# A change to a kernel

A Trainium2 kernel in Tile for eight cores. Each change is traced through the code before it is run; then its result is given, and at the end why.

## The reference

~~~python
import numpy as np
import jax
import jax.numpy as jnp
def _softmax(x, axis=-1):
    return jax.nn.softmax(x, axis=axis)
def _gelu(x):
    return jax.nn.gelu(x, approximate=True)
def _silu(x):
    return jax.nn.silu(x)
def _sigmoid(x):
    return jax.nn.sigmoid(x)
def _layernorm(x, axis=-1, eps=1e-05):
    m = jnp.mean(x, axis=axis, keepdims=True)
    v = jnp.var(x, axis=axis, keepdims=True)
    return (x - m) / jnp.sqrt(v + eps)
def _scatter_add(tgt, idx, src, axis=0):
    return tgt.at[idx].add(src)
def _segment_sum(src, seg, n):
    return jax.ops.segment_sum(src, seg, n)
kernel_name = 'mk_cond_resid_d1_seqx_r4_ac04f9'
def setup_float32(seed: int=0):
    np.random.seed(seed)
    _w = jnp.asarray
    def _rec_inputs():
        import jax
        import jax.numpy as jnp
        _rk = jax.random.key(0)
        x = -0.0003929 + 0.9999 * jax.random.normal(jax.random.fold_in(_rk, 1), (32, 64, 1024), jnp.float32)
        _lenS = 64 - jax.random.randint(jax.random.fold_in(_rk, 7), (32,), 0, max(1, 64 // 4) + 1, jnp.int32)
        _lenS2 = 64 - jax.random.randint(jax.random.fold_in(_rk, 8), (32,), 0, max(1, 64 // 4) + 1, jnp.int32)
        cond_512 = 0.00782532 + 1.00527 * jax.random.normal(jax.random.fold_in(_rk, 11), (32, 128), jnp.float32)
        return (x, cond_512)
    x, cond_512 = _rec_inputs()
    def _L0_cond_setup():
        import jax, jax.numpy as jnp
        from jax import lax
        import numpy as np
        CIN, COUT, K, STYLE_DIM = (64, 64, 3, 128)
        N_LAYERS = 4
        TYPES = ('same', 'upsample', 'same', 'downsample')
        SCALE = 1.0 / float(np.sqrt(CIN * K ** 2))
        EPS = 1e-08
        _BK = np.array([1.0, 3.0, 3.0, 1.0], dtype=np.float32)
        BLUR_K = _BK / _BK.sum()
        def _blur(x, kern, pad):
            B, C, _ = x.shape
            xp = jnp.pad(x, ((0, 0), (0, 0), (pad[0], pad[1])))
            w = jnp.broadcast_to(kern.astype(x.dtype)[None, None, :], (C, 1, kern.shape[0]))
            return lax.conv_general_dilated(xp, w, (1,), 'VALID', feature_group_count=C, dimension_numbers=('NCH', 'OIH', 'NCH'))
        def _conv_same(x, w):
            p = (K - 1) // 2
            return lax.conv_general_dilated(x[None], w, (1,), [(p, p)], dimension_numbers=('NCH', 'OIH', 'NCH'))[0]
        def _conv_down(x, w):
            return lax.conv_general_dilated(x[None], w, (2,), 'VALID', dimension_numbers=('NCH', 'OIH', 'NCH'))[0]
        def _conv_up(x, w_t):
            return lax.conv_transpose(x[None], w_t, (2,), 'VALID', dimension_numbers=('NCH', 'IOH', 'NCH'), transpose_kernel=True)[0]
        def _layer(x, style, w, b, mw, mb, typ):
            s = style @ mw.T + mb
            weight = SCALE * w * s[:, None, :, None]
            demod = lax.rsqrt(jnp.sum(weight * weight, axis=(2, 3)) + EPS)
            weight = weight * demod[:, :, None, None]
            blur_k = jnp.asarray(BLUR_K)
            if typ == 'same':
                out = jax.vmap(_conv_same)(x, weight) + b[None, :, None]
            elif typ == 'upsample':
                out = jax.vmap(_conv_up)(x, weight.transpose(0, 2, 1, 3)) + b[None, :, None]
                out = _blur(out, 2.0 * blur_k, (1, 1))
            elif typ == 'downsample':
                xb = _blur(x, blur_k, (2, 2))
                out = jax.vmap(_conv_down)(xb, weight) + b[None, :, None]
            else:
                raise NotImplementedError(typ)
            return out
        key = jax.random.key(0)
        ks = jax.random.split(key, 6)
        B, L = (16, 1024)
        return {'x': jax.random.normal(ks[0], (B, CIN, L), dtype=jnp.float32), 'style': jax.random.normal(ks[1], (B, STYLE_DIM), dtype=jnp.float32), 'weights': jax.random.normal(ks[2], (N_LAYERS, COUT, CIN, K), dtype=jnp.float32), 'biases': jax.random.normal(ks[3], (N_LAYERS, COUT), dtype=jnp.float32) * 0.1, 'mod_w': jax.random.normal(ks[4], (N_LAYERS, CIN, STYLE_DIM), dtype=jnp.float32) / np.sqrt(STYLE_DIM), 'mod_b': 1.0 + 0.1 * jax.random.normal(ks[5], (N_LAYERS, CIN), dtype=jnp.float32)}
    _L0_cond_all = _L0_cond_setup()
    _L0_cond_in = {k: v for k, v in _L0_cond_all.items() if k in ('weights', 'biases', 'mod_w', 'mod_b')}
    del _L0_cond_all
    return {'x': x, 'cond_512': cond_512, 'L0_cond_weights': _L0_cond_in['weights'], 'L0_cond_biases': _L0_cond_in['biases'], 'L0_cond_mod_w': _L0_cond_in['mod_w'], 'L0_cond_mod_b': _L0_cond_in['mod_b']}
def reference_float32(x, cond_512, L0_cond_weights, L0_cond_biases, L0_cond_mod_w, L0_cond_mod_b):
    import jax
    import jax.numpy as jnp
    def _L0_cond_ref(x, style, weights, biases, mod_w, mod_b):
        import jax, jax.numpy as jnp
        from jax import lax
        import numpy as np
        CIN, COUT, K, STYLE_DIM = (64, 64, 3, 128)
        N_LAYERS = 4
        TYPES = ('same', 'upsample', 'same', 'downsample')
        SCALE = 1.0 / float(np.sqrt(CIN * K ** 2))
        EPS = 1e-08
        _BK = np.array([1.0, 3.0, 3.0, 1.0], dtype=np.float32)
        BLUR_K = _BK / _BK.sum()
        def _blur(x, kern, pad):
            B, C, _ = x.shape
            xp = jnp.pad(x, ((0, 0), (0, 0), (pad[0], pad[1])))
            w = jnp.broadcast_to(kern.astype(x.dtype)[None, None, :], (C, 1, kern.shape[0]))
            return lax.conv_general_dilated(xp, w, (1,), 'VALID', feature_group_count=C, dimension_numbers=('NCH', 'OIH', 'NCH'))
        def _conv_same(x, w):
            p = (K - 1) // 2
            return lax.conv_general_dilated(x[None], w, (1,), [(p, p)], dimension_numbers=('NCH', 'OIH', 'NCH'))[0]
        def _conv_down(x, w):
            return lax.conv_general_dilated(x[None], w, (2,), 'VALID', dimension_numbers=('NCH', 'OIH', 'NCH'))[0]
        def _conv_up(x, w_t):
            return lax.conv_transpose(x[None], w_t, (2,), 'VALID', dimension_numbers=('NCH', 'IOH', 'NCH'), transpose_kernel=True)[0]
        def _layer(x, style, w, b, mw, mb, typ):
            s = style @ mw.T + mb
            weight = SCALE * w * s[:, None, :, None]
            demod = lax.rsqrt(jnp.sum(weight * weight, axis=(2, 3)) + EPS)
            weight = weight * demod[:, :, None, None]
            blur_k = jnp.asarray(BLUR_K)
            if typ == 'same':
                out = jax.vmap(_conv_same)(x, weight) + b[None, :, None]
            elif typ == 'upsample':
                out = jax.vmap(_conv_up)(x, weight.transpose(0, 2, 1, 3)) + b[None, :, None]
                out = _blur(out, 2.0 * blur_k, (1, 1))
            elif typ == 'downsample':
                xb = _blur(x, blur_k, (2, 2))
                out = jax.vmap(_conv_down)(xb, weight) + b[None, :, None]
            else:
                raise NotImplementedError(typ)
            return out
        out = x
        for i, typ in enumerate(TYPES):
            out = _layer(out, style, weights[i], biases[i], mod_w[i], mod_b[i], typ)
        return out
    x = x + _L0_cond_ref(x, cond_512, L0_cond_weights, L0_cond_biases, L0_cond_mod_w, L0_cond_mod_b)
    return x
_drawn_inputs = setup_float32
def setup_float32(seed=0):
    import zlib
    import numpy as np
    out = dict(_drawn_inputs(seed))
    spreads = {}
    factors = {}
    for name, (base, spread) in spreads.items():
        noise = np.random.default_rng([zlib.crc32(name.encode()), seed]).standard_normal(out[name].shape)
        drawn = base * np.exp(spread * noise) if base else spread * noise
        out[name] = jnp.asarray(drawn.astype(out[name].dtype))
    for name, factor in factors.items():
        out[name] = (out[name] * factor).astype(out[name].dtype)
    return out
def setup_inputs():
    return {k: jnp.asarray(v).astype(jnp.bfloat16) for k, v in setup_float32(0).items()}
def reference(**inputs):
    out = reference_float32(**{k: v.astype(jnp.float32) for k, v in inputs.items()})
    return jax.tree.map(lambda v: v.astype(jnp.bfloat16), out)
~~~

## The kernel

This version passes the check below. Lines that stand in the diff are not repeated here, as marked.

~~~python
import concourse.bass as bass
from concourse import mybir
from concourse.libnrt import (
    PhysicalAddress,
    get_dma_mask_from_physical,
    logical_to_physical_core_id,
)
F32 = mybir.dt.float32
# ... lines 9 to 20 stand in the diff
def kernel(tc, ins, outs):
    nc = tc.nc
    x, style = ins["x"], ins["cond_512"]
    w, bias = ins["L0_cond_weights"], ins["L0_cond_biases"]
    mw, mb = ins["L0_cond_mod_w"], ins["L0_cond_mod_b"]
# ... lines 26 to 169 stand in the diff
                    for c in range(2):
                        pe.matmul(
# ... lines 172 to 326 stand in the diff
~~~

## The check

Each version is built for the chip and then run in the instruction-level simulator with its race detector on. The run must end, and the outputs must be finite and agree with the reference within bounds. A version can fail by a data race, a semaphore race, a deadlock, NaN or inf, wrong values, a read of memory that it has not written, or a refusal by the build. The simulator fills memory that was never written with NaN and refuses most reads of bytes that still belong to an earlier tile. Tile gives a tile its slot at its first write; tiles of one tag take their slots in the order in which the code first writes them, while other ready work may be reordered; a deadlock over slots is found when the kernel is built. The race detector takes semaphore waits and drains, with what follows from them, as order. Queue order serves between TensorE's matmuls and transposes, except in the row-tile case below; on another engine it does not order a compute instruction's write after an earlier compute instruction's read, whatever the distance. It also counts as data races, when nothing orders them, two engines on one PSUM bank and 32-partition quadrant, reads included; two matmuls from different row tiles of one tiling mode into one bank and quadrant; and two Pool instructions in which different Q7 cores both read or both write the same 16 partitions, the cores being counted from each operand's start partition. A wait on an engine's compute instruction covers its earlier compute instructions. Most reads of SBUF or PSUM bytes last written under another tensor's name are refused, padding included.

## Change 1, to the kernel above

~~~diff
--- before.py
+++ after.py
@@ -9,12 +9,14 @@
 BF16 = mybir.dt.bfloat16
 ACT = mybir.ActivationFunctionType
 OP = mybir.AluOpType
-POOL = mybir.EngineType.Pool
+E = mybir.EngineType
 L = 1024
-CH = 512
-NCH = L // CH
+PAD = 3
 EPS = 1e-8 * 64 * 9
 CK = [1.0, 6.0, 15.0, 20.0, 15.0, 6.0, 1.0]
+CHUNKS = [(256, 256, 1, 0), (512, 256, 1, 0), (0, 256, 2, 768)]
+PIECES = [(252, 516), (0, 252), (516, 1024)]
+GROUPS = [(1, 4), (4, 8)]
 def input_shard_spec():
     ax = ("core_a", "core_b", "hbm")
     return {"x": (ax, None, None), "cond_512": (ax, None)}
@@ -26,144 +28,173 @@
     out = outs[0]
     pe, dve, act, pool = nc.tensor, nc.vector, nc.scalar, nc.gpsimd
     H = (slice(0, 64), slice(64, 128))
-    pid = nc.sync.partition_id()
     with tc.sbuf_pool(name="sb", bufs=1) as sb, tc.psum_pool(name="ps", bufs=1) as ps:
-        big = [0]
-        def bank(shape):
-            big[0] += 1
-            return ps.tile(shape, F32, name=f"bk{big[0]}", tag="bank", bufs=7)
-        mw_sb = sb.tile([128, 2, 128], BF16, name="mw_sb")
-        w_sb = sb.tile([128, 4, 192], BF16, name="w_sb")
-        st_sb = sb.tile([4, 128], BF16, name="st_sb")
-        mbb_sb = sb.tile([8, 64], BF16, name="mbb_sb")
-        X = sb.tile([128, 2, L], BF16, name="X")
+        n_bank = [0]
+        def bank(shape, tag="bank", bufs=5):
+            n_bank[0] += 1
+            return ps.tile(shape, F32, name=f"bk{n_bank[0]}", tag=tag, bufs=bufs)
+        edge_bank = lambda shape: bank(shape, "edge", 2)
+        T = lambda shape, dt, name: sb.tile(shape, dt, name=name)
+        zero = T([128, 64], BF16, "zero")
+        STY = T([128, 128], BF16, "STY")
+        MB = T([128, 64], BF16, "MB")
+        BI = T([128, 64], BF16, "BI")
+        warm = T([128, 1], F32, "warm")
+        eps = T([128, 1], F32, "eps")
+        mw_sb = T([128, 2, 128], BF16, "mw_sb")
+        w_sb = T([128, 4, 192], BF16, "w_sb")
+        X = T([128, 2, L], BF16, "X")
+        ident = T([128, 128], BF16, "ident")
+        CI = T([64, 7, 64], BF16, "CI")
+        Y = T([128, 2, L + 2 * PAD], BF16, "Y")
+        Z = T([128, 2, 20], F32, "Z")
+        Y2 = T([128, 2, 16], BF16, "Y2")
+        Y3 = T([128, 2, 16], F32, "Y3")
+        csz = [wd * ns for _, wd, ns, _ in CHUNKS]
+        Rcv = [T([128, 7, 2, c], BF16, f"rcv{j}") for j, c in enumerate(csz)]
+        O = [T([128, 2, c], BF16, f"O{j}") for j, c in enumerate(csz)]
+        styT = T([128, 2, 2, 2], BF16, "styT")
+        sty8 = styT[:].rearrange("p h a t -> p (h a t)")
+        mwT = T([128, 4, 64], BF16, "mwT")
+        WT = T([128, 4, 3, 64], BF16, "WT")
+        SQ = T([64, 4, 3, 64], BF16, "SQ")
+        s2q = T([64, 4, 8], BF16, "s2q")
+        s16 = T([128, 4, 4], F32, "s16")
+        sq = T([128, 4, 8], F32, "sq")
+        d16 = T([128, 4, 8], F32, "d16")
+        mbT = T([128, 4], F32, "mbT")
+        W1s = T([128, 2, 3, 64], BF16, "W1s")
+        W4s = T([128, 3, 64], F32, "W4s")
+        B0 = T([128, 2, 3, 64], BF16, "B0")
+        V = T([128, 2, 5, 64], BF16, "V")
+        W2c = T([128, 9, 64], BF16, "W2c")
+        G = T([128, 2, 7, 64], BF16, "G")
+        e23 = T([128, 2], F32, "e23")
+        dd = T([128, 2], F32, "dd")
+        db = T([128, 2], F32, "db")
+        sc2 = T([128, 2, 2], F32, "sc2")
+        sv = T([64, 8], BF16, "sv")
+        v3 = T([64, 8], F32, "v3")
+        v3b = T([64, 8], BF16, "v3b")
+        bt = T([128, 2], F32, "bt")
+        btt = T([128, 2], F32, "btt")
+        XB = T([128, 2, L], F32, "XB")
+        XE = T([128, 2, 2, 2], F32, "XE")
+        XBe = T([128, 2, 2, 5], BF16, "XBe")
         wv = w[:, :, :, :].rearrange("l o c k -> o l (c k)")
         xv = x[:, :, :].rearrange("(t h) c l -> t (h c) l", h=2)
-        nc.sync.dma_start(out=mw_sb[:], in_=mw[:, :, :].rearrange("(a b) c s -> (b c) a s", b=2))
-        nc.scalar.dma_start(out=w_sb[0:64], in_=wv)
-        nc.gpsimd.dma_start(out=st_sb[:], in_=style[:, :])
-        nc.sync.dma_start(out=mbb_sb[0:4], in_=mb[:, :])
-        nc.scalar.dma_start(out=mbb_sb[4:8], in_=bias[:, :])
-        nc.sync.dma_start(out=X[:, 0], in_=xv[0])
-        nc.scalar.dma_start(out=X[:, 1], in_=xv[1])
-        nc.sync.dma_start(out=w_sb[64:128, 1:3], in_=wv[:, 1:3])
-        ident = sb.tile([128, 128], BF16, name="ident")
-        pool.memset(ident[:], 0.0)
-        pool.affine_select(
-            out=ident[:], in_=ident[:], compare_op=OP.not_equal, fill=1.0,
-            base=0, pattern=[[-1, 128]], channel_multiplier=1,
-        )
-        CI = sb.tile([64, 7, 64], BF16, name="CI")
-        for k in range(7):
-            dve.tensor_scalar(CI[:, k], ident[0:64, 0:64], CK[k] / 32.0, None, op0=OP.mult)
-        eps = sb.tile([128, 1], F32, name="eps")
-        dve.memset(eps[:], EPS)
-        warm = sb.tile([128, 1], F32, name="warm")
-        act.activation(warm[:], eps[:], ACT.Sqrt)
-        Rcv = [[sb.tile([128, 2, CH], BF16, name=f"rcv{j}_{s}") for s in range(7)] for j in range(NCH)]
-        O = [sb.tile([128, 2, CH], BF16, name=f"O{j}") for j in range(NCH)]
+        wk = lambda rows, l, k: w_sb[rows, l].rearrange("p (c k) -> p k c", k=3)[:, k]
+        flat = lambda ap: ap.rearrange("p a b c -> p (a b c)")
+        def bc(ap, n):
+            return ap.unsqueeze(2).to_broadcast([ap.shape[0], 2, n])
         with tc.collective(
-            replica_groups=[list(range(8))],
-            shared_outs=[r[:] for rj in Rcv for r in rj],
-            sems=7 * NCH,
-        ) as cc:
-            p_st = bank([128, 512])
-            stv = p_st[:, 0:8].rearrange("p (a h t) -> p a h t", a=2, h=2)
-            pe.matmul(stv[:, 0], st_sb[:], ident[0:4, 0:4], start=True, stop=True)
-            pe.matmul(stv[:, 1], st_sb[:], ident[0:4, 0:4].rearrange("p (t h) -> p h t", t=2), start=True, stop=True)
-            styT = sb.tile([128, 2, 2, 2], BF16, name="styT")
-            dve.tensor_copy(styT[:].rearrange("p h a t -> p a h t"), stv)
-            p_mb = bank([128, 512])
+            replica_groups=[list(range(8))], shared_outs=[r[:] for r in Rcv], sems=7 * len(CHUNKS)
+        ) as cc, tc.manual_schedule(engines={E.PE, E.DVE, E.Activation, E.Pool, E.SP}):
+            S = bank([128, 512], "small", 1)
+            psv = S[:, 0:32].rearrange("p (l n) -> p l n", l=4)
+            p_mb = S[:, 32:36]
+            p_st = S[:, 40:48].rearrange("p (a h t) -> p a h t", a=2, h=2)
+            pdv = S[:, 64:96].rearrange("p (l n) -> p l n", l=4)
+            p_b = S[:, 96:104]
+            p_b2 = S[:, 104:106]
             def mm2(dst, lhsT, rhs, **kw):
                 for c in range(2):
                     pe.matmul(dst[H[c]], lhsT, rhs, **kw)
-            mm2(p_mb[:, 0:8], (mbb_sb[:]), ident[0:8, 0:8], start=True, stop=True)
-            mbT = sb.tile([128, 8], F32, name="mbT")
-            dve.tensor_copy(mbT[:], p_mb[:, 0:8])
+            def fill(n, cols):
+                for _ in range(n):
+                    mm2(S[:, 256 : 256 + cols], zero[:], zero[:, 0:1].to_broadcast([128, cols]), start=True, stop=True)
+            dve.memset(zero[:], 0.0)
+            dve.memset(STY[:], 0.0)
+            dve.memset(eps[:], EPS)
+            dve.memset(MB[:], 0.0)
+            dve.memset(BI[:], 0.0)
+            nc.sync.dma_start(out=STY[0:4], in_=style[:, :])
+            nc.scalar.dma_start(
+                out=mw_sb[:], in_=mw[:, :, :].rearrange("l c s -> (l c) s").rearrange("(p a) s -> p a s", a=2)
+            )
+            act.activation(warm[:], zero[:, 0:1], ACT.Sqrt)
+            nc.sync.dma_start(out=w_sb[0:64], in_=wv)
+            nc.scalar.dma_start(out=X[:, 0], in_=xv[0])
+            nc.sync.dma_start(out=MB[0:4], in_=mb[:, :])
+            nc.scalar.dma_start(out=BI[0:4], in_=bias[:, :])
+            nc.sync.dma_start(out=X[:, 1], in_=xv[1])
+            pool.memset(ident[:], 0.0)
+            pool.affine_select(
+                out=ident[:], in_=ident[:], compare_op=OP.not_equal, fill=1.0,
+                base=0, pattern=[[-1, 128]], channel_multiplier=1,
+            )
+            nc.gpsimd.dma_start(out=w_sb[64:128, 1:3], in_=wv[:, 1:3])
+            for ap in (Z[:], Y2[:], Y3[:], Y[:, :, 0:PAD], Y[:, :, L + PAD :]):
+                pool.memset(ap, 0.0)
+            for k in range(7):
+                dve.tensor_scalar(CI[:, k], ident[0:64, 0:64], CK[k] / 32.0, None, op0=OP.mult)
+            fill(8, 256)
+            pe.matmul(p_st[:, 0], STY[:], ident[:, 0:4], start=True, stop=True)
+            pe.matmul(p_st[:, 1], STY[:], ident[:, 0:4].rearrange("p (t h) -> p h t", t=2), start=True, stop=True)
+            dve.tensor_copy(styT[:].rearrange("p h a t -> p a h t"), p_st)
             p_mw = bank([128, 2, 128])
             for a in range(2):
                 pe.matmul(p_mw[:, a], mw_sb[:, a], ident[:], start=True, stop=True)
-            mwT = sb.tile([128, 4, 64], BF16, name="mwT")
-            act.copy(mwT[:], p_mw[:].rearrange("p a (b c) -> p (a b) c", b=2))
-            wk = lambda rows, l, k: w_sb[rows, l].rearrange("p (c k) -> p k c", k=3)[:, k]
-            WT = sb.tile([128, 4, 3, 64], BF16, name="WT")
-            SQ = sb.tile([64, 4, 3, 64], BF16, name="SQ")
-            p_wt = {}
-            for lp in (2, 0):
-                p_wt[lp] = bank([128, 2, 3, 64])
-                for l in (lp, lp + 1):
-                    for k in range(3):
-                        mm2(p_wt[lp][:, l - lp, k], (wk(H[0], l, k)), ident[0:64, 0:64], start=True, stop=True)
-            p_s = bank([128, 4, 8])
+            mwv = mwT[:].rearrange("p l c -> p (l c)").rearrange("p (q a) -> p a q", a=2)
+            dve.tensor_copy(mwv[:, :, 64:128], p_mw[:, :, 64:128])
+            act.copy(mwv[:, :, 0:64], p_mw[:, :, 0:64])
+            p_w23 = bank([128, 2, 3, 64])
+            p_w01 = bank([128, 2, 3, 64])
+            p_wt = {0: p_w01[:, 0], 1: p_w01[:, 1], 2: p_w23[:, 0], 3: p_w23[:, 1]}
+            for l in (2, 3, 0, 1):
+                for k in range(3):
+                    mm2(p_wt[l][:, k], wk(H[0], l, k), ident[0:64, 0:64], start=True, stop=True)
+            act.activation(SQ[:, 2], p_wt[2][0:64], ACT.Square)
+            dve.tensor_copy(WT[:, 3], p_wt[3])
             for l in range(4):
-                mm2(p_s[:, l], (mwT[:, l]), styT[:].rearrange("p h a t -> p (h a t)"), start=True, stop=True)
-            for lp in (2, 0):
-                act.activation(SQ[:, lp : lp + 2], p_wt[lp][0:64], ACT.Square)
-                dve.tensor_copy(WT[:, lp : lp + 2], p_wt[lp][:])
-            s_all = sb.tile([128, 4, 8], F32, name="s_all")
-            dve.tensor_tensor(s_all[:], p_s[:], mbT[:, 0:4].unsqueeze(2).to_broadcast([128, 4, 8]), op=OP.add)
-            s2q = sb.tile([64, 4, 8], BF16, name="s2q")
-            dve.tensor_tensor(s2q[:], s_all[0:64], s_all[0:64], op=OP.mult)
-            s16 = sb.tile([128, 4, 4], F32, name="s16")
-            for h in range(2):
-                pool.tensor_copy(s16[H[h]], s_all[H[h], :, 4 * h : 4 * h + 4])
-            p_d = bank([128, 4, 8])
-            for l in (2, 1, 0, 3):
-                for k in range(3):
-                    mm2(p_d[:, l], (SQ[:, l, k]), s2q[:, l], start=(k == 0), stop=(k == 2))
-            sq = sb.tile([128, 4, 8], F32, name="sq")
-            act.activation(sq[:], p_d[:], ACT.Sqrt, bias=eps[:])
-            d_all = sb.tile([128, 4, 8], F32, name="d_all")
-            dve.reciprocal(d_all[:], sq[:])
-            d16 = sb.tile([128, 4, 4], F32, name="d16")
-            for h in range(2):
-                dve.tensor_copy(d16[H[h]], d_all[H[h], :, 4 * h : 4 * h + 4])
-            W2c = sb.tile([128, 9, 64], BF16, name="W2c")
-            pA = bank([128, 5, 64])
-            pB = bank([128, 4, 64])
+                mm2(psv[:, l], MB[:], ident[:, l : l + 1].to_broadcast([128, 8]), start=(l == 0), stop=False, skip_group_check=True)
+            for l in (2, 3, 0, 1):
+                kw = dict(start=False, stop=True, skip_group_check=True)
+                pe.matmul(psv[H[0], l], mwT[:, l], sty8, **kw)
+                pe.matmul(psv[H[1], l, 0:4], mwT[:, l], sty8[:, 4:8], **kw)
+            act.activation(s2q[:], psv[0:64], ACT.Square)
+            dve.tensor_copy(s16[:], psv[:, :, 0:4])
+            act.activation(SQ[:, 0:2], p_w01[0:64], ACT.Square)
+            pool.tensor_scalar(W4s[:], WT[:, 3], s16[:, 3, 1:2], None, op0=OP.mult)
+            pool.tensor_tensor(e23[:], s16[:, 2, 2:4], s16[:, 1, 2:4], op=OP.mult)
+            pool.tensor_tensor(SQ[:, 3], WT[0:64, 3], WT[0:64, 3], op=OP.mult)
+            for t in range(2):
+                act.activation(W1s[:, t], p_wt[0], ACT.Copy, scale=s16[:, 0, 2 + t : 3 + t])
+            pA = edge_bank([128, 5, 64])
+            pB = edge_bank([128, 4, 64])
             first = {0: True, 1: True}
-            for t in (2, 0, 1):
+            def blur_w(t):
                 for par in (0, 1):
                     Ks = list(range(par, 7, 2))
                     u0 = Ks[0] - t
                     up = u0 % 2
                     pos = (u0 + 2) // 2 if up == 0 else (u0 + 1) // 2
-                    dst = (pA if up == 0 else pB)[:, pos : pos + len(Ks)]
                     mm2(
-                        dst, (wk(H[0], 1, t)), CI[:, par:7:2], start=first[up], stop=(t == 1), skip_group_check=True
+                        (pA if up == 0 else pB)[:, pos : pos + len(Ks)], wk(H[0], 1, t), CI[:, par:7:2],
+                        start=first[up], stop=(t == 1), skip_group_check=True,
                     )
                     first[up] = False
+            def demod(l):
+                for k in range(3):
+                    kw = dict(start=(k == 0), stop=(k == 2), skip_group_check=True)
+                    pe.matmul(pdv[H[0], l], SQ[:, l, k], s2q[:, l], **kw)
+                    pe.matmul(pdv[H[1], l, 0:4], SQ[:, l, k], s2q[:, l, 4:8], **kw)
+            def rsqrt(rows, l, cols):
+                act.activation(sq[rows, l, cols], pdv[rows, l, cols], ACT.Sqrt, bias=eps[rows])
+                dve.reciprocal(d16[rows, l, cols], sq[rows, l, cols])
+            blur_w(2)
+            demod(2)
+            rsqrt(slice(0, 128), 2, slice(0, 4))
+            dve.tensor_scalar(B0[:, 0], WT[:, 3], s16[:, 3, 0:1], d16[:, 2, 0:1], op0=OP.mult, op1=OP.mult)
+            act.activation(B0[:, 1], W4s[:], ACT.Copy, scale=d16[:, 2, 1:2])
+            blur_w(0)
+            blur_w(1)
+            mm2(p_mb, BI[:], ident[:, 0:4], start=True, stop=True)
+            demod(0)
+            demod(1)
+            dve.tensor_copy(mbT[:], p_mb)
             act.copy(W2c[:, 0:5], pA[:])
-            act.copy(W2c[:, 5:9], pB[:])
-            W1s = sb.tile([128, 2, 3, 64], BF16, name="W1s")
-            for t in range(2):
-                dve.tensor_scalar(W1s[:, t], WT[:, 0], s16[:, 0, 2 + t : 3 + t], None, op0=OP.mult)
-            W4s = sb.tile([128, 2, 3, 64], F32, name="W4s")
-            for t in range(2):
-                pool.tensor_scalar(W4s[:, t], WT[:, 3], s16[:, 3, t : t + 1], None, op0=OP.mult)
-            B0 = sb.tile([128, 2, 3, 64], BF16, name="B0")
-            for t in range(2):
-                dve.tensor_scalar(B0[:, t], W4s[:, t], d16[:, 2, t : t + 1], None, op0=OP.mult)
-            Y = sb.tile([128, 2, L], BF16, name="Y")
-            def conv(dst, c0, n, wts, src, taps, center):
-                order = [center] + [q for q in taps if q != center]
-                for i, q in enumerate(order):
-                    lo, hi = max(c0, -q), min(c0 + n, L - q)
-                    for r in range(2):
-                        for c in range(2):
-                            pe.matmul(
-                                dst[r][H[c], lo - c0 : hi - c0], wts(r, c, q), src[H[r], c, lo + q : hi + q],
-                                start=(i == 0), stop=(i == len(order) - 1), skip_group_check=True,
-                            )
-            def conv1(j):
-                p = [bank([128, CH]) for _ in range(2)]
-                conv(p, j * CH, CH, lambda r, c, q: W1s[H[r], c, q + 1], X, [-1, 0, 1], 0)
-                for r in range(2):
-                    act.activation(
-                        Y[:, r, j * CH : (j + 1) * CH], p[r][:], ACT.Identity,
-                        bias=mbT[:, 4:5], scale=d16[:, 0, r : r + 1],
-                    )
-            conv1(0)
+            dve.tensor_copy(W2c[:, 5:9], pB[:])
             pV = [bank([128, 5, 64]) for _ in range(2)]
             for t3 in range(3):
                 for r in range(2):
@@ -172,155 +203,200 @@
                             pV[r][H[c], t3 : t3 + 3], wk(H[r], 2, t3), B0[H[r], c],
                             start=(t3 == 0), stop=(t3 == 2), skip_group_check=True,
                         )
-            e23 = sb.tile([128, 2], F32, name="e23")
-            pool.tensor_tensor(e23[:], s16[:, 2, 2:4], s16[:, 1, 2:4], op=OP.mult)
-            V = sb.tile([128, 2, 5, 64], BF16, name="V")
-            for r in range(2):
-                dve.tensor_scalar(V[:, r], pV[r][:], e23[:, r : r + 1], None, op0=OP.mult)
-            conv1(1)
+            demod(3)
+            rsqrt(slice(0, 128), slice(0, 2), slice(0, 4))
+            dve.tensor_tensor(dd[:], d16[:, 0, 0:2], d16[:, 1, 0:2], op=OP.mult)
+            dve.tensor_scalar(db[:], d16[:, 1, 0:2], mbT[:, 0:1], None, op0=OP.mult)
+            for s0 in range(2):
+                dve.tensor_scalar(V[:, 0, s0:5:2], pV[0][:, s0:5:2], e23[:, 0:1], None, op0=OP.mult)
+                act.activation(V[:, 1, s0:5:2], pV[1][:, s0:5:2], ACT.Copy, scale=e23[:, 1:2])
+            act.activation(sv[:], psv[0:64, 2], ACT.Copy, scale=mbT[0:64, 1:2])
+            act.copy(WT[:, 2], p_wt[2])
+            def conv1(j, on_dve):
+                c0, c1 = PIECES[j]
+                p = [bank([128, 512]) for _ in range(2)]
+                for i, q in enumerate((0, -1, 1)):
+                    lo, hi = max(c0, -q), min(c1, L - q)
+                    for r in range(2):
+                        for c in range(2):
+                            pe.matmul(
+                                p[r][H[c], lo - c0 : hi - c0], W1s[H[r], c, q + 1], X[H[r], c, lo + q : hi + q],
+                                start=(i == 0), stop=(i == 2), skip_group_check=True,
+                            )
+                for r in range(2):
+                    dst, src = Y[:, r, PAD + c0 : PAD + c1], p[r][:, 0 : c1 - c0]
+                    if r in on_dve:
+                        dve.tensor_scalar(dst, src, dd[:, r : r + 1], db[:, r : r + 1], op0=OP.mult, op1=OP.add)
+                    else:
+                        act.activation(dst, src, ACT.Identity, scale=dd[:, r : r + 1], bias=db[:, r : r + 1])
+            conv1(0, (0,))
             pG = [bank([128, 7, 64]) for _ in range(2)]
             us = [-2, 0, 2, 4, 6, -1, 1, 3, 5]
-            for i, u in enumerate(us):
-                s0 = u % 2
-                ns = 3 if s0 == 0 else 2
-                q0 = (s0 + u - 4) // 2 + 3
-                for r in range(2):
-                    for c in range(2):
-                        pe.matmul(
-                            pG[r][H[c], q0 : q0 + ns], W2c[H[r], i], V[H[r], c, s0:5:2],
-                            start=(i == 0), stop=(i == 8), skip_group_check=True,
-                        )
-            G = sb.tile([128, 2, 7, 64], BF16, name="G")
-            dve.tensor_scalar(G[:, 0], pG[0][:], d16[:, 1, 0:1], None, op0=OP.mult)
-            act.activation(G[:, 1], pG[1][:], ACT.Copy, scale=d16[:, 1, 1:2])
-            sv = sb.tile([64, 8], BF16, name="sv")
-            b2x = sb.tile([128, 1], F32, name="b2x")
-            pool.tensor_scalar(b2x[:], mbT[:, 5:6], 2.0, None, op0=OP.mult)
-            dve.tensor_scalar(sv[:], s_all[0:64, 2], b2x[0:64], None, op0=OP.mult)
-            p_b = ps.tile([128, 512], F32, name="p_b", tag="small")
+            def g_part(lst):
+                for i in lst:
+                    u = us[i]
+                    s0 = u % 2
+                    ns = 3 if s0 == 0 else 2
+                    q0 = (s0 + u - 4) // 2 + 3
+                    for r in range(2):
+                        for c in range(2):
+                            pe.matmul(
+                                pG[r][H[c], q0 : q0 + ns], W2c[H[r], i], V[H[r], c, s0:5:2],
+                                start=(i == 0), stop=(i == 8), skip_group_check=True,
+                            )
+            g_part(range(9))
+            for k in range(3):
+                pe.matmul(p_b[0:64], WT[0:64, 2, k], sv[:], start=(k == 0), stop=(k == 2))
+            rsqrt(slice(0, 64), 2, slice(4, 8))
+            rsqrt(slice(0, 128), 3, slice(0, 4))
+            dve.scalar_tensor_tensor(v3[:], p_b[0:64], 2.0, d16[0:64, 2], op0=OP.mult, op1=OP.mult)
+            dve.scalar_tensor_tensor(v3b[:], v3[:], mbT[0:64, 2:3], psv[0:64, 3], op0=OP.add, op1=OP.mult)
             for k in range(3):
                 for c in range(2):
-                    pe.matmul(p_b[H[c], 0:8], WT[0:64, 2, k], sv[:], start=(k == 0), stop=(k == 2))
-            v3 = sb.tile([64, 8], F32, name="v3")
-            dve.tensor_tensor(v3[:], p_b[0:64, 0:8], d_all[0:64, 2], op=OP.mult)
-            v3b = sb.tile([64, 8], BF16, name="v3b")
-            dve.scalar_tensor_tensor(v3b[:], v3[:], mbT[0:64, 6:7], s_all[0:64, 3], op0=OP.add, op1=OP.mult)
-            p_b2 = ps.tile([128, 512], F32, name="p_b2", tag="small")
-            for k in range(3):
-                for c in range(2):
-                    pe.matmul(p_b2[H[c], 0:8], WT[0:64, 3, k], v3b[:], start=(k == 0), stop=(k == 2))
-            bt = sb.tile([128, 2], F32, name="bt")
-            for h in range(2):
-                cols = slice(4 * h + 2, 4 * h + 4)
-                dve.tensor_tensor(bt[H[h]], p_b2[H[h], cols], d_all[H[h], 3, cols], op=OP.mult)
-            btt = sb.tile([128, 2], F32, name="btt")
-            dve.tensor_scalar(btt[:], bt[:], mbT[:, 7:8], None, op0=OP.add)
-            XB = sb.tile([128, 2, L], F32, name="XB")
-            for t in range(2):
-                pool.tensor_scalar(XB[:, t], X[:, t], btt[:, t : t + 1], None, op0=OP.add)
-            XE = sb.tile([128, 2, 2, 2], F32, name="XE")
-            xe_src = X[:].rearrange("p t (a b) -> p t a b", b=2)[:, :, 0 : 512 : 511]
-            pool.tensor_scalar(XE[:], xe_src, mbT[:, 7:8], None, op0=OP.add)
-            Ye = sb.tile([128, 2, 12], BF16, name="Ye")
-            Z = sb.tile([128, 2, 20], F32, name="Z")
-            Y2 = sb.tile([128, 2, 16], BF16, name="Y2")
-            Y3 = sb.tile([128, 2, 16], F32, name="Y3")
-            XBe = sb.tile([128, 2, 2, 5], BF16, name="XBe")
-            for tl in (Ye, Z, Y2, Y3):
-                pool.memset(tl[:], 0.0)
-            for t in range(2):
-                for sd in range(2):
-                    a = 0 if sd == 0 else L - 5
-                    pool.tensor_scalar(
-                        Ye[:, t, 1 + 5 * sd : 6 + 5 * sd], Y[:, t, a : a + 5], d16[:, 1, t : t + 1], None, op0=OP.mult
-                    )
-            pz = [ps.tile([128, 2, 2, 10], F32, name=f"pz{r}", tag="bank", bufs=7) for r in range(2)]
-            yev = Ye[:].rearrange("p t (s e) -> p t s e", s=2)
-            for r in range(2):
-                for k in (0, 2, 1):
-                    if k == 1:
-                        o_, n, a = 1, 4, 1
-                    else:
-                        o_, n, a = 0, 5, (1 if k == 0 else 0)
                     pe.matmul(
-                        pz[r][H[r], :, :, o_ : o_ + 2 * n - 1 : 2], wk(H[r], 1, k), yev[H[r], :, :, a : a + n],
-                        start=(k == 0), stop=(k == 1), skip_group_check=True,
-                    )
-            for r in range(2):
-                for t in range(2):
-                    dve.tensor_scalar(
-                        Z[H[r], t, 1:19].rearrange("p (s e) -> p s e", s=2), pz[r][H[r], t, :, 0:9],
-                        s16[H[r], 1, t : t + 1], mbT[H[r], 5:6], op0=OP.mult, op1=OP.add,
-                    )
-            def blur(dst, src4, n, sc, tmpn):
-                a = sb.tile([128, 2, 2, n], F32, name=tmpn + "a")
-                b = sb.tile([128, 2, 2, n], F32, name=tmpn + "b")
-                pool.tensor_tensor(a[:], src4[:, :, :, 1 : 1 + n], src4[:, :, :, 2 : 2 + n], op=OP.add)
-                pool.tensor_tensor(b[:], src4[:, :, :, 0:n], src4[:, :, :, 3 : 3 + n], op=OP.add)
-                for t in range(2):
-                    dve.scalar_tensor_tensor(a[:, t], a[:, t], 3.0, b[:, t], op0=OP.mult, op1=OP.add)
-                    dve.tensor_scalar(dst[:, t], a[:, t], sc(t), None, op0=OP.mult)
-            sc2 = sb.tile([128, 2, 2], F32, name="sc2")
-            pool.tensor_scalar(sc2[:, 0], s16[:, 2, 0:2], 0.25, None, op0=OP.mult)
-            pool.tensor_scalar(sc2[:, 1], s16[:, 3, 0:2], 0.125, None, op0=OP.mult)
-            blur(
-                Y2[:, :, 1:15].rearrange("p t (s e) -> p t s e", s=2), Z[:].rearrange("p t (s e) -> p t s e", s=2),
-                7, lambda t: sc2[:, 0, t : t + 1], "b2",
-            )
-            p3 = [ps.tile([128, 2, 2, 6], F32, name=f"p3{r}", tag="bank", bufs=7) for r in range(2)]
-            y2v = Y2[:].rearrange("p t (s e) -> p t s e", s=2)
-            for r in range(2):
-                for k in range(3):
-                    pe.matmul(p3[r][H[r]], WT[H[r], 2, k], y2v[H[r], :, :, k : k + 6], start=(k == 0), stop=(k == 2))
-            for r in range(2):
-                for t in range(2):
-                    dve.tensor_scalar(
-                        Y3[H[r], t, 2:14].rearrange("p (s e) -> p s e", s=2), p3[r][H[r], t],
-                        d16[H[r], 2, t : t + 1], mbT[H[r], 6:7], op0=OP.mult, op1=OP.add,
-                    )
-            blur(XBe, Y3[:].rearrange("p t (s e) -> p t s e", s=2), 5, lambda t: sc2[:, 1, t : t + 1], "b3")
-            p4 = [ps.tile([128, 2, 2], F32, name=f"p4{r}", tag="bank", bufs=7) for r in range(2)]
-            for k in range(3):
+                        p_b2[H[c]], WT[0:64, 3, k], v3b[:, 4 * c + 2 : 4 * c + 4], start=(k == 0), stop=(k == 2)
+                    )
+            for a, b in ((0, 4), (4, 7)):
+                dve.tensor_copy(G[:, 0, a:b], pG[0][:, a:b])
+                act.copy(G[:, 1, a:b], pG[1][:, a:b])
+            dve.tensor_tensor(bt[:], p_b2, d16[:, 3, 2:4], op=OP.mult)
+            dve.tensor_scalar(btt[:], bt[:], mbT[:, 3:4], None, op0=OP.add)
+            def xb(a, b, t, eng):
+                if eng is act:
+                    act.activation(XB[:, t, a:b], X[:, t, a:b], ACT.Identity, bias=btt[:, t : t + 1])
+                else:
+                    eng.tensor_scalar(XB[:, t, a:b], X[:, t, a:b], btt[:, t : t + 1], None, op0=OP.add)
+            xb(256, 512, 0, act)
+            xb(256, 512, 1, act)
+            def main(j):
+                c0, wd, ns, stride = CHUNKS[j]
+                n = wd * ns
+                p = [bank([128, n]) for _ in range(2)]
+                order = [3, 0, 1, 2, 4, 5, 6]
+                for i, q in enumerate(order):
+                    for r in range(2):
+                        for c in range(2):
+                            src = Y[H[r], c, c0 + q : c0 + q + max(n, (ns - 1) * stride + wd)]
+                            if ns > 1:
+                                src = bass.AP(src.tensor, src.offset, [list(src.ap[0]), [stride, ns], [1, wd]])
+                            pe.matmul(p[r][H[c]], G[H[r], c, q], src, start=(i == 0), stop=(i == 6))
+                return p
+            def finish(j, p):
+                c0, wd, ns, stride = CHUNKS[j]
                 for r in range(2):
-                    for c in range(2):
-                        pe.matmul(
-                            p4[r][H[c]], WT[H[r], 3, k], XBe[H[r], c, :, k : k + 3 : 2], start=(k == 0), stop=(k == 2)
+                    sc = d16[:, 3, 2 + r : 3 + r]
+                    for s_ in range(ns):
+                        a, b, o_ = c0 + s_ * stride, c0 + s_ * stride + wd, s_ * wd
+                        lo, hi = (2 if a == 0 else 0), (wd - 2 if b == L else wd)
+                        dve.scalar_tensor_tensor(
+                            O[j][:, r, o_ + lo : o_ + hi], p[r][:, o_ + lo : o_ + hi], sc,
+                            XB[:, r, a + lo : a + hi], op0=OP.mult, op1=OP.add,
                         )
-            for r in range(2):
-                for sd in range(2):
-                    j, a = (0, 0) if sd == 0 else (NCH - 1, CH - 2)
-                    dve.scalar_tensor_tensor(
-                        O[j][:, r, a : a + 2], p4[r][:, sd], d16[:, 3, 2 + r : 3 + r], XE[:, r, sd],
-                        op0=OP.mult, op1=OP.add,
-                    )
-            for j in range(NCH):
-                c0 = j * CH
-                p = [bank([128, CH]) for _ in range(2)]
-                conv(p, c0, CH, lambda r, c, q: G[H[r], c, q + 3], Y, list(range(-3, 4)), 0)
-                a = 2 if j == 0 else 0
-                b = CH - 2 if j == NCH - 1 else CH
-                for r in range(2):
-                    dve.scalar_tensor_tensor(
-                        O[j][:, r, a:b], p[r][:, a:b], d16[:, 3, 2 + r : 3 + r], XB[:, r, c0 + a : c0 + b],
-                        op0=OP.mult, op1=OP.add,
-                    )
-                for arm in tc.SwitchCoreId([POOL], n=256):
+            def send(j):
+                for arm in tc.SwitchCoreId([E.Pool], n=256):
                     rank = arm.logical % 8
                     node = arm.node_id_4
                     phys = [logical_to_physical_core_id(arm.logical - rank + i, node) for i in range(8)]
                     if rank:
                         pa = PhysicalAddress.from_phys(phys[0], node_id=node)
                         cc.remote_dma(
-                            Rcv[j][rank - 1][:], O[j][:], remote_sem=cc.sems[7 * j + rank - 1],
+                            Rcv[j][:, rank - 1], O[j][:], remote_sem=cc.sems[7 * j + rank - 1],
                             pid=pa.pnc, routing_id=pa.rid,
                             dma_engine_mask=get_dma_mask_from_physical(phys[rank], phys[0]),
                         )
                     else:
-                        cc.wait_entry_barrier(synchronizes=[Rcv[j][0][:]])
+                        cc.wait_entry_barrier(synchronizes=[Rcv[j][:]])
                         for s in range(7):
                             n = get_dma_mask_from_physical(phys[s + 1], phys[0]).bit_count()
-                            cc.wait_inc(cc.sems[7 * j + s], n, acquire=[Rcv[j][s][:]])
-                ov = out[:, :, c0 : c0 + CH].rearrange("(r t h) c l -> r (h c) t l", t=2, h=2)
-                nc.sync.dma_start(out=ov[0], in_=O[j][:], cond=(pid == 0))
-                for s in range(7):
-                    nc.sync.dma_start(out=ov[s + 1], in_=Rcv[j][s][:], cond=(pid == 0))
+                            cc.wait_inc(cc.sems[7 * j + s], n, acquire=[Rcv[j][:, s]])
+            ov = out[:, :, :].rearrange("(q h) c l -> (h c) q l", h=2)
+            pid = nc.sync.partition_id()
+            def store(j, r0, r1):
+                c0, wd, ns, stride = CHUNKS[j]
+                src = O[j][:] if r0 == 0 else Rcv[j][:, r0 - 1 : r1 - 1].rearrange("p r t c -> p (r t) c")
+                for s_ in range(ns):
+                    a = c0 + s_ * stride
+                    nc.sync.dma_start(
+                        out=ov[:, 2 * r0 : 2 * r1, a : a + wd], in_=src[:, :, s_ * wd : (s_ + 1) * wd],
+                        cond=(pid == 0),
+                    )
+            conv1(1, ())
+            p0 = main(0)
+            conv1(2, ())
+            finish(0, p0)
+            send(0)
+            xe_src = X[:].rearrange("p t (a b) -> p t a b", b=2)[:, :, 0:512:511]
+            pool.tensor_scalar(XE[:], xe_src, mbT[:, 3:4], None, op0=OP.add)
+            pool.tensor_scalar(sc2[:, 0], s16[:, 2, 0:2], 0.25, None, op0=OP.mult)
+            pool.tensor_scalar(sc2[:, 1], s16[:, 3, 0:2], 0.125, None, op0=OP.mult)
+            xb(512, 768, 0, act)
+            xb(512, 768, 1, act)
+            for a, b in ((0, 256), (768, 1024)):
+                for t in range(2):
+                    xb(a, b, t, act)
+            pz = [edge_bank([128, 2, 2, 10]) for r in range(2)]
+            for r in range(2):
+                for k, o_, n, a in ((0, 0, 5, 1), (2, 0, 5, 0), (1, 1, 4, 1)):
+                    e0 = Y[H[r], 0, PAD - 1 + a : PAD - 1 + a + n]
+                    e4 = bass.AP(e0.tensor, e0.offset, [list(e0.ap[0]), [L + 2 * PAD, 2], [L - 4, 2], [1, n]])
+                    pe.matmul(
+                        pz[r][H[r], :, :, o_ : o_ + 2 * n - 1 : 2], wk(H[r], 1, k), e4,
+                        start=(k == 0), stop=(k == 1), skip_group_check=True,
+                    )
+            p1 = main(1)
+            for r in range(2):
+                for sd in range(2):
+                    dve.tensor_tensor(
+                        Z[H[r], :, 1 + 9 * sd : 10 + 9 * sd], pz[r][H[r], :, sd, 0:9], bc(s16[H[r], 1, 0:2], 9),
+                        op=OP.mult,
+                    )
+            dve.tensor_scalar(Z[:, :, 1:19], Z[:, :, 1:19], mbT[:, 1:2], None, op0=OP.add)
+            def blur(dst, src4, n, sc, nm):
+                a = T([128, 2, 2, n], F32, nm + "a")
+                b = T([128, 2, 2, n], F32, nm + "b")
+                dve.tensor_tensor(a[:], src4[:, :, :, 1 : 1 + n], src4[:, :, :, 2 : 2 + n], op=OP.add)
+                dve.tensor_tensor(b[:], src4[:, :, :, 0:n], src4[:, :, :, 3 : 3 + n], op=OP.add)
+                dve.scalar_tensor_tensor(flat(a[:]), flat(a[:]), 3.0, flat(b[:]), op0=OP.mult, op1=OP.add)
+                dve.tensor_tensor(dst, a[:].rearrange("p t s n -> p t (s n)"), bc(sc, 2 * n), op=OP.mult)
+            blur(Y2[:, :, 1:15], Z[:].rearrange("p t (s e) -> p t s e", s=2), 7, sc2[:, 0], "b2")
+            finish(1, p1)
+            send(1)
+            p3 = [edge_bank([128, 2, 2, 6]) for r in range(2)]
+            y2v = Y2[:].rearrange("p t (s e) -> p t s e", s=2)
+            for r in range(2):
+                for k in range(3):
+                    pe.matmul(p3[r][H[r]], WT[H[r], 2, k], y2v[H[r], :, :, k : k + 6], start=(k == 0), stop=(k == 2))
+            p2 = main(2)
+            for r in range(2):
+                dve.tensor_tensor(
+                    Y3[H[r], :, 2:14], p3[r][H[r]].rearrange("p t s n -> p t (s n)"), bc(d16[H[r], 2, 0:2], 12),
+                    op=OP.mult,
+                )
+            dve.tensor_scalar(Y3[:, :, 2:14], Y3[:, :, 2:14], mbT[:, 2:3], None, op0=OP.add)
+            blur(
+                XBe[:].rearrange("p t s n -> p t (s n)"), Y3[:].rearrange("p t (s e) -> p t s e", s=2),
+                5, sc2[:, 1], "b3",
+            )
+            p4 = [edge_bank([128, 2, 2]) for r in range(2)]
+            for k in range(3):
+                for r in range(2):
+                    for c in range(2):
+                        pe.matmul(
+                            p4[r][H[c]], WT[H[r], 3, k], XBe[H[r], c, :, k : k + 3 : 2],
+                            start=(k == 0), stop=(k == 2),
+                        )
+            finish(2, p2)
+            for r in range(2):
+                for sd in range(2):
+                    dve.scalar_tensor_tensor(
+                        O[2][:, r, 510 * sd : 510 * sd + 2], p4[r][:, sd], d16[:, 3, 2 + r : 3 + r], XE[:, r, sd],
+                        op0=OP.mult, op1=OP.add,
+                    )
+            send(2)
+            store(0, 0, 1)
+            store(1, 0, 1)
+            for j in range(3):
+                if j == 2:
+                    store(2, 0, 1)
+                for g in GROUPS:
+                    store(j, *g)
~~~

### Trace

1. Hunks in order.
   - Header: `CH` and `NCH` become `CHUNKS`, `PIECES`, `GROUPS`; `PAD` is added.
   - Pools: tag "bank" goes from 7 to 5, "edge" 2 is added, "small" stays at 1. Tiles are declared up front and `Rcv` is one tile per chunk.
   - Schedule: `tc.manual_schedule` covers five engines; semaphores are `7 * len(CHUNKS)`.
   - Small bank `S`: psv 0:32, p_mb 32:36, p_st 40:48, pdv 64:96, p_b 96:104, p_b2 104:106, fill 256:512.
   - Weights: biases are seeded through the PE, `d1` moves from `G` into `Y`, and `Y` is padded.
   - Main: chunks 256..512, 512..768, then both ends. Edge path reads `Y` by hand-built APs; sends and stores are regrouped.

2. PSUM space: 5 + 2 + 1 = 8 banks, exactly the eight per partition.

3. Does one group in `S` clear another's bits while it is open? The seed `start=(l == 0)` clears the bank in both halves. Seeds l=1..3 meet clear bits and overwrite. The `mwT` matmuls with start=False then add. No other start into `S` comes between: fill and p_st are before, `demod(2)` is after. By the PSUM page of the Trainium skill, start clears bits and not data, so later reads of psv keep their sums. Each `demod(l)` runs k=0,1,2 without another start in the same half; p_mb, p_b and p_b2 likewise. The accumulations survive.

4. psv rows 64:128, columns 4:8 get only the seed. Who reads them? `s16` takes `psv[:, :, 0:4]`; `s2q`, `sv` and `v3b` take rows 0:64. Nobody does. That region never gets a stop, and p_mb follows without `skip_group_check`; the seeds do carry the skip. A builder objection there cannot be derived from these lines.

5. Row tiles: in `S`, matmuls use K=128 or rows 0:64, so there is no second 64-row tile. `pV`, `pG`, conv1, main, pz, p3 and p4 give bank r only operands from H[r]. ACT and DVE both read p_w23, p_mw and psv, but each is one tile, where Tile serializes same-bank engine pairs. Closed.

6. Slots of "bank": p_mw, p_w23, p_w01, pV0, pV1 fill five. conv1(0) needs two: p_mw's copies and p_w01's readers (`SQ`, `W1s`) come earlier in the code, as does `act.copy(WT[:, 2], p_wt[2])`. pG takes two more after `V` has read pV. conv1(1), main(0) and conv1(2) need six slots in turn; conv1(1) is evacuated before main(0), and main(0) lives until `finish(0)`, leaving three. Edge: pA, pB, then pz, p3, p4, each read before the next pair's first write. Every release depends on instructions printed earlier, so program order has no cycle.

7. Pool blocks in `send(0)` on rank 0 before `sc2` and `XE`. Could a peer need something from that Pool first? Peers' sends depend on their own `finish`, and the arm for rank 0 only waits. `sc2` merely comes late. Semaphores: 7·2+6=20 is the last of 21; each is raised by one sender and awaited once. Destination `Rcv[j][:, rank - 1]` matches its acquire slice. No semaphore race appears.

8. `mw`: row 2p+a sits at [p,a]; the transpose gives [s,a,p], and `mwv[s,a,q]` is column 2q+a. Correct. `MB` rows 4..127 are zero, so `ident[:, l:l+1]` selects mb row l.

9. Sample indices: sty8 column is 4h+2a+t. `psv[H[1], l, 0:4]` uses columns 4:8, as the old `s16[H[1]]` did. `d16[:, 3, 2:4]` matches the old column 4h+2. `d16[0:64, 2]` is filled by columns 0:4, then `rsqrt(slice(0, 64), 2, slice(4, 8))`, before v3 reads it.

10. Algebra: `Y` = dd·conv + db = d1(d0·conv + b0), and `G` loses d1. v3 carries the factor 2 that `b2x` had. Equal.

11. Coverage of `Y`: main(0) reads padded 256..517, original 253..514, inside piece 252..515. main(1) reads original 509..770, from pieces 0 and 2. main(2), q=6, reads padded 6..261 and 774..1029; the last index 1029 is in the memset pad. Moving [2,256] into out 512 is a shape split like p_st's [2,2] against four columns, which the kernel's removed code used too.

12. pz: e0 starts at padded 2+a, original a-1, with side step 1020, so side 1 gives 1019+a. The old `Ye` gave the same: side 0 e-1, side 1 1019+e. The highest padded index is 3+1020+4=1027, a zeroed pad column. `Y` already holds d1, which `Ye` multiplied in.

13. Blur: Z views have e=10, n=7, last slice 3:10; Y3 e=8, n=5, 3:8. Borders 0 and 19 come from the Pool memset. `bc` shapes [64,2,9], [64,2,12], [128,2,14] agree. Each DVE instruction has at most one PSUM input: psv with v3, pz with s16, p_b with d16.

14. `finish(2)` writes columns 2:256 and 256:510; the p4 writes fill 0:2 and 510:512. XB is filled over all four quarters by ACT. The stores' q index is 2·rank+t, and GROUPS give Rcv 0:3 and 3:7, so all 32 samples are stored. W4s, e23 and SQ[:,3] on Pool use SBUF only and start at partition 0.

15. WT: only layers 2 and 3 are written; reads are WT[:,2], WT[:,3] and p_wt[0]. No unwritten layer is touched.

16. Forecast: no fault met. The riskiest new access is the start=False accumulation of psv in the shared bank `S`, closed by the l==0 seed with no start between. Residual risk lies in the hand-built APs, the unstopped seed columns and `manual_schedule`. A pass is expected.

Verdict before the run: it passes the check (chance of passing: 82 in 100).

### Result

The version passed the check.

## Why change 1 passed

A near version gave wrong values:

~~~text
AssertionError: relative error 6.560991e-01 > 2e-2
assert 0.6560991174714077 < 0.02
~~~

From that version to this one:

~~~diff
--- before.py
+++ after.py
@@ -148,5 +148,5 @@
             dve.tensor_copy(WT[:, 3], p_wt[3])
             for l in range(4):
-                mm2(psv[:, l], MB[:], ident[:, l : l + 1].to_broadcast([128, 8]), start=True, stop=False, skip_group_check=True)
+                mm2(psv[:, l], MB[:], ident[:, l : l + 1].to_broadcast([128, 8]), start=(l == 0), stop=False, skip_group_check=True)
             for l in (2, 3, 0, 1):
                 kw = dict(start=False, stop=True, skip_group_check=True)
~~~

The easiest place to break is the `psv` sum in the shared bank `S`. Four seeds put mod_b there, then the `mwT` matmuls add style·mod_w with `start=False`.

The deciding rule is from the Trainium skill's PSUM page: a start clears the written bits, not the data, over the whole 2 KiB bank in the quadrants it writes. A matmul without start adds where the bit is set and overwrites where it is clear.

`start=(l == 0)` clears the bits once in each half. Seeds l=1, 2, 3 find clear bits, overwrite and set them, so all four layers' bits are set when the `mwT` matmuls arrive. No other start into `S` falls between; `demod(2)` comes later, when the sums need no more adding.

The near version differs only in `start=True`. Its seed for l=3 clears the bits of l=0, 1 and 2 again. Their `mwT` matmuls then overwrite the seed, and only l=3 keeps mod_b. As mod_b is drawn around 1.0, the styles of three layers are badly wrong but finite, which fits `relative error 6.560991e-01 > 2e-2`. The message names no line; the single differing line pins it. By the same page a chip would give wrong sums without an error (not run).

The trace in hindsight. Step 3 decided it: it found the single clear at l=0 and the later seeds setting their own bits, exactly what the near version breaks. Step 7 is false in "Pool blocks in `send(0)` on rank 0" so far as it rests on the waits: `cc.wait_inc` by default executes nothing and holds no engine; this core's later accesses to the buffers in `acquire=` wait. Its count 7·2+6=20 holds. The pass settles, for the build and simulator, the doubts over the unstopped seed columns (rows 64:128, columns 4:8), the hand-built APs and `tc.manual_schedule`. Steps 4 and 16 had left those open.

To carry over. When several groups are packed into one PSUM bank and accumulated later with `start=False`, check that only the first of their matmuls into that bank and quadrant carries start and that no other start falls between it and their last `start=False` matmul, because every such start clears the bits of the groups already seeded.
